# A change to a kernel

A Trainium2 kernel in raw Bass. Each change is traced through the code before it is run; then its result is given, and at the end why.

## The inputs

From the reference program:

~~~python
kernel_name = 'mk_metaformer_d2_conv_nhwc512_r4_a82363'
~~~

The reference program's inputs, by name, type and shape:

~~~text
x: float32 [16, 16, 16, 128]
L0_conv_Wq: float32 [128, 64]
L0_conv_bq: float32 [64]
L0_conv_Wk: float32 [128, 64]
L0_conv_bk: float32 [64]
L0_conv_Wv: float32 [128, 64]
L0_conv_bv: float32 [64]
L0_conv_Wr: float32 [64, 128]
L0_conv_br: float32 [128]
L0_ffn_Wg: float32 [128, 8]
L0_ffn_W1: float32 [8, 128, 512]
L0_ffn_b1: float32 [8, 512]
L0_ffn_W2: float32 [8, 512, 128]
L0_ffn_b2: float32 [8, 128]
L1_conv_kernel: float32 [3, 3, 16, 128]
L1_conv_bias: float32 [128]
L1_ffn_W1: float32 [512, 128]
L1_ffn_b1: float32 [512]
L1_ffn_W2: float32 [512, 512]
L1_ffn_b2: float32 [512]
L1_ffn_W3: float32 [128, 512]
L1_ffn_b3: float32 [128]
~~~

## The kernel

This version passes the check below. Parts that the changes do not touch are left out, as marked.

~~~python
from contextlib import ExitStack
import concourse.bass as bass
from concourse import mybir
F32 = mybir.dt.float32
F16 = mybir.dt.float16
BF16 = mybir.dt.bfloat16
ACT = mybir.ActivationFunctionType
ALU = mybir.AluOpType
AX = mybir.AxisListType
B, HW, C = 16, 16, 128
NPOS = HW * HW
TOK = B * NPOS
TILE = 512
IPT = TILE // NPOS
NT = TOK // TILE
PAIRS = NT // 2
QT = TILE // 128
DIM = 64
NE, HID = 8, 512
MC = HID // 128
TAPS = 9
PAD = HW + 2
STEPS = NPOS - 1
DT = 1.0 / STEPS
SUM = 4 * B
FULL = 6 * B
SCALE_V = 2.0 ** 8
SCALE_Y = 2.0 ** 18
SCALE_U = 2.0 ** 16
COEF = (DT / 2, DT, DT / 6)
COEF_OF = (0, 0, 1, 2)
LN_CONV, LN_TOK = 1e-6, 1e-5
GROUPS = NT * NE
SPG = 2
# ... lines 35 to 43 stand in the diff
S_STAT = S_TAIL + 1
S_CONV = S_STAT + 2 * NT
S_OUT = S_CONV + 2 * B
CONV_START = 4
CONV_PER_SLOT = (2, 2, 3, 3, 2, 2, 3, 2, 2, 2, 2, 2)
OGB = 4
OG = B // OGB
S_PLAIN = S_OUT + OG
# ... lines 52 to 54 left out
def build(nc, scores, x, wkq, wv, wr, bkq, bv, br, wg, w1, b1, w2, b2, ck, cb, r1, r2, r3, r3n, rb1, rb2, rb3, ident,
          iota, sel_e, out):
    ctx = ExitStack()
    with ctx:
        def sb(name, shape, dt=F32):
            return ctx.enter_context(nc.sbuf_tensor(name, shape, dt))
        def sem(name):
            return ctx.enter_context(nc.semaphore(name))
        X = sb("X", [128, TOK])
        N = sb("N", [128, TOK])
        ONES = sb("ONES", [128, 128])
        ID = sb("ID", [128, 128])
        D4 = sb("D4", [128, 4, TILE])
        SQ4 = sb("SQ4", [128, 4, TILE])
# ... lines 69 to 75 left out
        KQ = D
        V = sb("V", [DIM, 2, TILE])
# ... lines 78 to 96 left out
        W1HL, W2HL = sb("W1HL", [128, 2 * NE * HID], F16), sb("W2HL", [128, 2 * NE * HID], F16)
# ... lines 98 to 100 left out
        B1 = sb("B1", [128, NE * MC])
        B2 = sb("B2", [128, NE])
        B1E, B2E = sb("B1E", [128, MC]), sb("B2E", [128, 1])
# ... lines 104 to 108 left out
        G16 = G[:, 0:2048].bitcast(F16).rearrange("p (h m n) -> p h m n", h=2, m=MC)
# ... lines 110 to 115 left out
        NHL = sb("NHL", [128, TOK])
        W1F = NHL[:, :]
        NH = NHL[:, 0:TOK // 2].bitcast(F16)
        NL = NHL[:, TOK // 2:TOK].bitcast(F16)
# ... lines 120 to 122 left out
        NPF, NPH, NPL = (a.rearrange("p (y x) -> p y x", y=PAD) for a in
                         (G[:, 0:PADDED], G[:, PADDED:3 * PADDED // 2].bitcast(F16),
                          G[:, 3 * PADDED // 2:2 * PADDED].bitcast(F16)))
        CKH, CKL = sb("CKH", [128, TAPS * 128], F16), sb("CKL", [128, TAPS * 128], F16)
        PNH, PNL = sb("PNH", [128, PT], F16), sb("PNL", [128, PT], F16)
# ... lines 128 to 130 left out
        PGH = SQ[:, 0, :].bitcast(F16)[:, 0:2 * MC * PT].rearrange("p (a n) -> p a n", a=2)
        PGL = SQ[:, 1, :].bitcast(F16)[:, 0:2 * MC * PT].rearrange("p (a n) -> p a n", a=2)
        PACC = SD[:, 0, :].rearrange("p (e n) -> p e n", e=NE)
        PMO = sb("PMO", [128, PT])
        RH2, RL2 = sb("RH2", [128, MC, MC, 128], F16), sb("RL2", [128, MC, MC, 128], F16)
        RH3, RL3 = sb("RH3", [128, MC, 128], F16), sb("RL3", [128, MC, 128], F16)
        RHU = sb("RHU", [128, 3, MC, MC, 128], F16)
        RLU = sb("RLU", [128, 3, MC, MC, 128], F16)
        IDU, IDV = sb("IDU", [128, 128], BF16), sb("IDV", [128, 128], BF16)
        RB1, RB2 = sb("RB1", [128, MC]), sb("RB2", [128, MC])
        RB3, RB3D = sb("RB3", [128, 1]), sb("RB3D", [128, 1])
        G0 = sb("G0", [128, MC])
        CW = sb("CW", [128, MC, B])
        CI = sb("CI", [128, 4, MC, 2, B], F16)
# ... lines 145 to 150 stand in the diff
        Y = sb("Y", [128, B])
        YB = sb("YB", [128, B])
        UNSCALE = sb("UNSCALE", [128, B])
        HA, HB = sb("HA", [128, MC, 2, B], F16), sb("HB", [128, MC, 2, B], F16)
        HSS = sb("HSS", [128, MC, 2, B], F16)
        XIN = N[:, :].rearrange("p (t q c) -> p t q c", t=NT, q=QT)
        YS = N[:, :].rearrange("p (b s) -> p b s", b=B)
# ... lines 158 to 164 stand in the diff
        x_tr, x_c = sem("x_tr"), sem("x_c")
        ln_mean, ln_dev, ln_sq, ln_var, ln_log, ln_sd, ln_out = (
            sem("ln_" + k) for k in ("mean", "dev", "sq", "var", "log", "sd", "out"))
        at_pk, at_pv, at_kq, at_v, at_mk, at_mv, at_exp = (sem("at_" + k) for k in ("pk", "pv", "kq", "v", "mk", "mv", "exp"))
        at_tr, at_tk, at_prod, at_rp, at_gd, at_gds = (sem("at_" + k) for k in ("tr", "tk", "prod", "rp", "gd", "gds"))
        at_o, at_ot, at_y, at_x = (sem("at_" + k) for k in ("o", "ot", "y", "x"))
        g_l, g_v, g_e, g_ss, g_st, g_stc, g_sc = (sem("g_" + k) for k in ("l", "v", "e", "ss", "st", "stc", "sc"))
        pm_n, pm_s, pm_h, pm_g, pm_hi, pm_lo, pm_w, pm_e, pm_x, pm_ln, cv_p = (
            sem("pm_" + k) for k in ("n", "s", "h", "g", "hi", "lo", "w", "e", "x", "ln", "conv"))
        n_hi, n_lo, st_out, sc_in = (sem(k) for k in ("n_hi", "n_lo", "st_out", "sc_in"))
        mo_h, mo_hi, mo_f, mo_lo, mo_acc, mo_y, mo_x = (sem("mo_" + k) for k in ("h", "hi", "f", "lo", "acc", "y", "x"))
        b1e, b2e = sem("b1e"), sem("b2e")
        st_mean, st_dev, st_sq, st_var = (sem("st_" + k) for k in ("mean", "dev", "sq", "var"))
        cn_v, cn_s, cn_f, cn_h, cn_l, np_zero = (sem(k) for k in ("cn_v", "cn_s", "cn_f", "cn_h", "cn_l", "np_zero"))
        cv_p2, cv_y, cv_x = sem("cv_p2"), sem("cv_y"), sem("cv_x")
# ... lines 180 to 186 stand in the diff
            return bass.ts(2 * i + par, TILE)
        SMALL = [(WKQ[:, :], wkq), (WV[:, :], wv), (WR[:, :], wr), (BKQ[:, :], bkq),
                 (BV[:, :], bv), (BR[:, :], br), (WG[:, :], wg), (B1[:, :], b1), (B2[:, :], b2),
                 (CB[:, :], cb), (IOTA[:, :], iota), (SELE[:, :, :], sel_e)]
        ODE = [(RB1[:, :], rb1), (RB2[:, :], rb2), (RB3[:, :], rb3), (R1K[:, :], r1), (R2F, r2), (R3F, r3), (R3N, r3n)]
        flat_w, quarters = "p e m n -> p (e m n)", "p (q n) -> p q n"
        def quarter(q):
            parts = [(W1H.rearrange(flat_w), W1L.rearrange(flat_w), W1F, SCALE_M),
                     (W2H.rearrange(flat_w), W2L.rearrange(flat_w), W2F, SCALE_M),
                     (RH2[:].rearrange(flat_w), RL2[:].rearrange(flat_w), R2F, SCALE_V),
                     (RH3[:].rearrange("p m n -> p (m n)"), RL3[:].rearrange("p m n -> p (m n)"), R3F, DT / 6 * SCALE_Y),
                     (CKH[:, :], CKL[:, :], CK[:, :, :].rearrange("p t n -> p (t n)"), SCALE_C)]
            return [(*(a.rearrange(quarters, q=4)[:, bass.ds(q, 1)] for a in p[:3]), p[3]) for p in parts]
        def fused_quarter(q):
            return [(*(a[:, c, bass.ds(q, 1)].rearrange("p k m n -> p k (m n)") for a in (RHU, RLU)),
                     W13F[:, bass.ds(q, 1)], SCALE_U * COEF[c]) for c in range(3)]
# ... lines 203 to 209 left out
        def count(s, j, layer, h):
            return 16 * s + 4 * j + 2 * layer + h + 1
# ... lines 212 to 220 left out
        def moe_round(step, expert, i, late=True):
            def beside(slot):
                if late:
# ... lines 224 to 227 left out
        def moe_tail(step, expert):
            step(S_TAIL, False, lambda slot: expert(GROUPS - 1, slot + SLOTS))
        @block.sync
        def _(sp):
            sp.dma_start(ID[:, :], ident).then_inc(id_in, 16)
            for t in range(NT):
                sp.dma_start(XIN[:, t], x[t * TILE:(t + 1) * TILE, :].rearrange("(q p) c -> p q c", p=128)).then_inc(x_in[t], 16)
            for dst, src in SMALL:
                sp.dma_start(dst, src).then_inc(w_in, 16)
            for dst, src in ODE:
                sp.dma_start(dst, src).then_inc(rk_in, 16)
# ... lines 239 to 260 left out
        def _(gp):
            nc.gpsimd.memset(CK[:, :, :], 0.0).then_inc(ck_zero, 1)
            g = nc.gpsimd
            gp.wait_ge(rk_in, 16 * len(ODE))
            gp.wait_ge(mw_in, 32)
            gp.wait_ge(ck_in, 16 * 8)
            for q in range(4):
                for hi, _lo, src, scale in quarter(q):
                    t = g.tensor_scalar(hi, src, scale, None, ALU.mult)
# ... lines 270 to 281 stand in the diff
            def gelu_low(i, m):
                gp.wait_ge(mo_f, MC * i + m + 1)
                g.tensor_tensor(GL[:, m], GF[:, m % 2], GH[:, m], ALU.subtract).then_inc(mo_lo, 1)
            def add(i):
                gp.wait_ge(mo_y, PIECES * (i + 1))
                tok = bass.ts(i // NE if isinstance(i, int) else gp.snap(i // NE), TILE)
                g.tensor_tensor(X[:, tok], X[:, tok], TMP, ALU.add).then_inc(mo_x, 1)
# ... lines 289 to 314 stand in the diff
                g.tensor_tensor(X[:, tok], X[:, tok], TMPC, ALU.add).then_inc(cv_x, 1)
            gp.wait_ge(cv_x, B)
# ... lines 317 to 325 stand in the diff
        @block.tensor
        def _(pe):
            mm = nc.tensor.matmul
            def layer_norm(p, beside):
                def mean(t):
                    mm(PS[t][:, :], ONES[:, :], X[:, bass.ts(t, TILE)], start=True, stop=True).then_inc(ln_mean, 1)
                for t in range(NT // 2):
                    mean(t)
                for t in range(NT):
                    pe.wait_ge(ln_sq, NT * p + t + 1)
                    mm(PS[t][:, :], ONES[:, :], SQ4[:, t % 4], start=True, stop=True).then_inc(ln_var, 1)
# ... lines 337 to 341 left out
            for t in range(NT):
# ... lines 343 to 345 left out
                for q in range(QT):
                    tr = nc.tensor.transpose(PA[t % 2][:, bass.ts(q, 128)], XIN[:, t, q], ID[:, :])
# ... lines 348 to 350 left out
            def fuse(half):
                if half == 0:
                    pe.wait_ge(rk_in, 16 * len(ODE))
                    pe.wait_ge(ln_log, NT // 2)
                    for k in range(MC):
                        t = mm(PS[k][:, :], R3N[:, bass.ts(k, 128)], R1K[:, :], start=True, stop=True)
# ... lines 357 to 359 left out
            def project(i):
                for par in range(2):
                    mm(PS[4 + par][:, :], WKQ[:, :], N[:, tile(i, par)], start=True, stop=True).then_inc(at_pk, 1)
                for par in range(2):
                    mm(PS[6 + par][0:DIM, :], WV[:, :], N[:, tile(i, par)], start=True, stop=True).then_inc(at_pv, 1)
            def attention_round(i, nxt=True):
                for par in range(2):
                    pe.wait_ge(at_exp, 2 * i + par + 1)
                    for q in range(QT):
                        t = nc.tensor.transpose(PA[par][:, bass.ts(q, 128)], KQ[:, par, bass.ts(q, 128)], ID[:, :])
# ... lines 370 to 372 left out
                for par in range(2):
                    pe.wait_ge(at_tk, 2 * i + par + 1)
                    for b in range(IPT):
                        for h in range(2):
                            t = mm(PB[par][0:DIM, bass.ts(b, DIM)], TK[:, par, 2 * b + h, 0:DIM],
                                   TK[:, par, 2 * b + h, DIM:128], start=(h == 0), stop=(h == 1))
                    t.then_inc(at_gd, 1)
                for par in range(2):
                    pe.wait_ge(at_gds, 2 * i + par + 1)
                    for b in range(IPT):
                        t = mm(PA[par][:, bass.ts(b, NPOS)], GD[:, par, b], V[:, par, bass.ts(b, NPOS)],
                               start=True, stop=True)
                    t.then_inc(at_o, 1)
                for par in range(2):
                    pe.wait_ge(at_ot, 2 * i + par + 1)
                    mm(PB[par][:, :], WR[:, :], OT[:, par], start=True, stop=True).then_inc(at_y, 1)
# ... lines 389 to 395 left out
            def logits(half):
                if half == 0:
                    pe.wait_ge(w_lo, 4)
                    pe.wait_ge(ln_log, NT + NT // 2)
                    for m in range(MC):
                        t = mm(PS[1][:, m:m + 1], R1K[:, bass.ts(m, 128)], RB3[:, :], start=(m == 0), stop=(m == MC - 1))
                    t.then_inc(rk_g0, 1)
                for t in range(NT // 2 * half, NT // 2 * (half + 1)):
                    pe.wait_ge(ln_out, NT + t + 1)
                    for n in range(QT * t, QT * (t + 1)):
                        r = mm(PS[0][:, bass.ts(n, NE)], N[:, bass.ts(n, 128)], WG[:, :], start=True, stop=True)
# ... lines 407 to 409 left out
            def turn(half):
                for b in range(B):
                    t = nc.tensor.transpose(PS[4 + b // 4][0:NE, bass.ts(b % 4, 128)], GP[:, 2 * b + half], ID[:, :])
                    if b % 4 == 3:
                        t.then_inc(g_st, 1)
            pe.wait_ge(g_ss, 1)
            turn(0)
            pe.wait_ge(g_stc, 4)
            for e in range(NE):
                t = mm(PS[3][:, bass.ts(e, PT)], SELE[:, e], STC[:, :], start=True, stop=True)
# ... lines 420 to 422 left out
            def down(e):
                pe.wait_ge(pm_lo, e + 1)
                acc = PS[2][:, bass.ts(e, PT)]
                for m in range(MC):
                    c = bass.ts(m, PT)
                    mm(acc, W2H[:, e, m], PGH[:, e % 2, c], start=(m == 0), stop=False)
                    mm(acc, W2L[:, e, m], PGH[:, e % 2, c], start=False, stop=False)
                    t = mm(acc, W2H[:, e, m], PGL[:, e % 2, c], start=False, stop=(m == MC - 1))
                t.then_inc(pm_w, 1)
            for e in range(NE):
                if e >= 2:
                    pe.wait_ge(pm_g, e - 1)
                for m in range(MC):
                    h = PS[e % 2][:, bass.ts(m, PT)]
                    mm(h, W1H[:, e, m], PNH[:, :], start=True, stop=False)
                    mm(h, W1L[:, e, m], PNH[:, :], start=False, stop=False)
                    t = mm(h, W1H[:, e, m], PNL[:, :], start=False, stop=True)
# ... lines 440 to 446 left out
            mm(PA[0][:, 0:PT], ONES[:, :], XP[:, :], start=True, stop=True).then_inc(ln_mean, 1)
            pe.wait_ge(ln_sq, 2 * NT + 1)
            mm(PB[0][:, 0:PT], ONES[:, :], SQ[:, 0, 0:PT], start=True, stop=True).then_inc(ln_var, 1)
            pe.wait_ge(ck_in, 16 * 8)
            pe.wait_ge(pm_ln, 1)
            for n in range(SUB):
                y, x_ = n // 2, n % 2
                t = mm(PA[1][:, 0:B], CK[:, 3 * (y + 1) + x_ + 1], corners(PMO[:, :])[:, :, y, x_],
# ... lines 455 to 457 left out
            mm(PA[0][:, 0:B], ONES[:, :], X1[:, :], start=True, stop=True).then_inc(ln_mean, 1)
            pe.wait_ge(ln_sq, 2 * NT + 2)
            mm(PB[0][:, 0:B], ONES[:, :], SQ[:, 0, 0:B], start=True, stop=True).then_inc(ln_var, 1)
            pe.wait_ge(rk_y, 1)
            for m in range(MC):
                t = mm(PS[3][:, bass.ts(m, B)], R1K[:, bass.ts(m, 128)], Y[:, :], start=(m == 0), stop=(m == MC - 1))
            t.then_inc(rk_u0, 1)
            PP, PK = (PS[0:2], PS[2:4]), PS[4]
            W = 2 * 2 * B
# ... lines 467 to 473 stand in the diff
                        for k in ks:
                            mm(out[m // 2][:, 2 * B * (m % 2):2 * B * (m % 2) + B], lo[:, k, m], src[:, k, 0],
                               start=False, stop=False)
                def high(ks, ms, stop):
                    for m in ms:
                        for k in ks:
                            t = mm(out[m // 2][:, bass.ts(m % 2, 2 * B)], hi[:, k, m], src[:, k], start=False,
                                   stop=(stop and m % 2 == 1 and k == 3))
                    return t
                pe.wait_ge(rk_hi, count(s, j, lay, 0))
                low((0, 1), range(MC))
# ... lines 485 to 491 stand in the diff
                pe.wait_ge(rk_lo, count(s, j, lay, 1))
                high((2, 3), (0, 1), True).then_inc(rk_p, 1)
                high((1,), (3,), False)
# ... lines 495 to 506 stand in the diff
                    pe.wait_ge(mo_y, PIECES * g)
                for lay, m, k in PE_ORDER[slot] if slot < SLOTS else ():
                    if lay == 0:
                        if k == 0 and m >= 2:
                            pe.wait_ge(mo_f, MC * g + m - 1)
                        w = (W1L if k == 1 else W1H)
                        v = (NL if k == 2 else NH)[:, bass.ts(g // NE, TILE)]
# ... lines 514 to 523 left out
                    t = mm(out[:, :], w, v, start=start, stop=stop)
                    if k == 2 and lay == 0:
                        t.then_inc(mo_h, 1)
                    elif stop:
                        t.then_inc(mo_acc, 1)
            def keep_clock():
                mm(PS[7][:, :], CKH[:, 0:128], CKL[:, 0:TILE], start=True, stop=True)
            def statistics(t, slot):
                if 4 <= slot < 11 or slot == SLOTS - 1:
                    keep_clock()
                if slot < 4:
                    r = mm(PS[5][:, bass.ts(slot, 128)], ONES[:, :], X[:, bass.ds(t * TILE + 128 * slot, 128)],
# ... lines 536 to 539 left out
                if 0 <= q < 4:
                    if q == 0:
                        pe.wait_ge(st_sq, t + 1)
                    r = mm(PS[6][:, bass.ts(q, 128)], ONES[:, :], SQ[:, 0, bass.ts(q, 128)], start=True, stop=True)
                    if q == 3:
                        r.then_inc(st_var, 1)
            def conv(t, slot):
# ... lines 547 to 550 left out
                for n in range(begin, begin + CONV_PER_SLOT[c]) if c >= 0 else ():
# ... lines 552 to 557 left out
                    r = mm(PS[5][:, 0:NPOS], (CKL if k == 1 else CKH)[:, bass.ts(tap, 128)],
                           (NPL if k == 2 else NPH)[:, dy:dy + HW, dx:dx + HW], start=(n == 0), stop=(n == 3 * TAPS - 1))
                    if n == 3 * TAPS - 1:
                        r.then_inc(cv_p2, 1)
            def step(s, first, beside=lambda slot: None, r=0):
                for j in range(4):
# ... lines 564 to 588 stand in the diff
            pe.wait_ge(n_lo, 1)
            pe.wait_ge(g_sc, 8)
            step(0, True)
            moe_round(step, expert, -1, late=False)
            with pe.Fori(0, GROUPS - 1) as i:
                moe_round(step, expert, i)
# ... lines 595 to 600 left out
            with pe.Fori(0, B) as t:
                for r in range(2):
                    step(S_CONV + 2 * t + r, False, lambda slot, t=t: conv(t, slot), r)
            def give(i, slot):
                keep_clock()
                q = slot - 2
                if 0 <= q < OGB:
                    if q == 0:
                        pe.wait_ge(o_s, i + 1)
                    r = nc.tensor.transpose(PS[5][:, bass.ts(q, 128)], FIRST_SUM[:, q], ID[:, :])
                    if q == OGB - 1:
                        r.then_inc(o_tr, 1)
                if slot == 7:
                    pe.wait_ge(o_c, i + 1)
            with pe.Fori(0, OG) as i:
                step(S_OUT + i, False, lambda slot, i=i: give(i, slot))
# ... lines 617 to 624 stand in the diff
                    t = nc.tensor.transpose(PS[i][:, bass.ts(q, 128)], second_sum(i)[:, q], ID[:, :])
                t.then_inc(o_tr, 1)
        @block.scalar
        def _(act):
            A = nc.scalar.activation
            def layer_norm(p, eps):
# ... lines 631 to 701 left out
            for e in range(NE):
# ... lines 703 to 705 left out
                for m in range(MC):
                    c = bass.ts(m, PT)
                    t = A(PGF[:, e % 2, c], PS[e % 2][:, c], ACT.Gelu, bias=B1[:, MC * e + m:MC * e + m + 1], scale=1.0 / SCALE_M)
# ... lines 709 to 721 left out
            def expert(g, slot):
                first = isinstance(g, int) and g == 0
                if slot in ACT_ORDER:
                    m, full = ACT_ORDER[slot]
# ... lines 726 to 728 left out
                    else:
                        act.wait_ge(mo_h, MC * g + m + 1)
                        if m == 0:
                            act.wait_ge(b1e, g + 1)
                            if not first:
                                act.wait_ge(mo_acc, g)
                    A(GF[:, m % 2] if full else GH[:, m], PS[5 + m % 2][:, :], ACT.Gelu,
                      bias=B1E[:, m:m + 1], scale=1.0 / SCALE_M).then_inc(mo_f if full else mo_hi, 1)
            def statistics(t, slot):
                if slot == 10:
                    act.wait_ge(st_dev, t + 1)
                    A(SQ[:, 0], DD[:, bass.ts(t, TILE)], ACT.Square).then_inc(st_sq, 1)
                if slot == 14:
                    act.wait_ge(st_var, t + 1)
                    nc.scalar.copy(LV[:, bass.ts(t, TILE)], PS[6][:, :]).then_inc(cn_v, 1)
# ... lines 744 to 752 left out
            def step(s, first, beside=lambda slot: None, r=0):
                for j in range(4):
                    for lay, hi, scale in ((0, HA, SCALE_U), (1, HB, SCALE_V)):
                        for h in range(2):
                            act.wait_ge(rk_r, count(s, j, lay, h))
                            src, full = (PSUM[:, 2 * lay + h, c:c + 2 * B].rearrange("p (m b) -> p m b", m=2) for c in (SUM, FULL))
                            A(hi[:, 2 * h:2 * h + 2, 0], src, ACT.Tanh, scale=1.0 / scale).then_inc(rk_hi, 1)
                            A(full, src, ACT.Tanh, scale=1.0 / scale).then_inc(rk_f, 1)
                        beside(8 * r + 2 * j + lay)
            act.wait_ge(w_lo, 4)
            step(0, True)
            moe_round(step, expert, -1, late=False)
# ... lines 765 to 775 left out
            with act.Fori(0, B) as t:
                for r in range(2):
                    step(S_CONV + 2 * t + r, False, lambda slot, t=t: conv(t, slot), r)
# ... lines 779 to 782 left out
            with act.Fori(0, OG) as i:
                step(S_OUT + i, False, lambda slot, i=i: give(i, slot))
            with act.Fori(S_PLAIN, STEPS) as s:
# ... lines 786 to 790 left out
        def _(dve):
            v = nc.vector
            TT, TS, STT = v.tensor_tensor, v.tensor_scalar, v.scalar_tensor_tensor
            def layer_norm(p):
                for i in range(NT // 4):
                    for k in range(4):
                        dve.wait_ge(ln_mean, NT * p + 4 * i + k + 1)
                        TT(D4[:, k], X[:, bass.ts(4 * i + k, TILE)], PS[4 * i + k][:, :], ALU.subtract).then_inc(ln_dev, 1)
                    for k in range(4):
                        dve.wait_ge(ln_sd, NT * p + 4 * i + k + 1)
                        TT(N[:, bass.ts(4 * i + k, TILE)], D4[:, k], SQ4[:, k], ALU.mult).then_inc(ln_out, 1)
# ... lines 802 to 808 left out
            def maxima(i, which):
                src, done, at_m = ((KQ, at_kq, at_mk), (V, at_v, at_mv))[which]
                for par in range(2):
                    dve.wait_ge(done, 2 * i + par + 1)
                    v.tensor_reduce(NM[:, par, bass.ts(which, IPT)], src[0:DIM, par].rearrange("p (b n) -> p b n", b=IPT),
                                    AX.X, ALU.max, negate=True).then_inc(at_m, 1)
            def attention_round(i, nxt=True):
                if nxt:
                    maxima(i + 1, 0)
                for par in range(2):
                    dve.wait_ge(at_rp, 2 * i + par + 1)
                    dve.wait_ge(at_gd, 2 * i + par + 1)
                    for b in range(IPT):
                        t = TS(GD[:, par, b, 0:DIM], PB[par][0:DIM, bass.ts(b, DIM)], RP[:, par, b:b + 1], None, ALU.mult)
                    t.then_inc(at_gds, 1)
                for hi, lo, src, scale in fused_quarter(i):
                    t = TS(hi, src, scale, None, ALU.mult)
# ... lines 826 to 834 left out
            def residual(i):
                for par in range(2):
                    dve.wait_ge(at_y, 2 * i + par + 1)
                    STT(X[:, tile(i, par)], PB[par][:, :], BR[:, :], X[:, tile(i, par)], ALU.add, ALU.add).then_inc(at_x, 1)
            def low_halves(i):
                dve.wait_ge(w_hi, i + 1)
                for hi, lo, src, scale in quarter(i):
                    STT(lo, src, scale, hi, ALU.mult, ALU.subtract)
                dve.wait_ge(u_hi, i + 1)
                for hi, lo, src, scale in fused_quarter(i):
                    t = STT(lo, src, scale, hi, ALU.mult, ALU.subtract)
                t.then_inc(w_lo, 1)
            def reciprocals(i):
                for par in range(2):
                    dve.wait_ge(at_exp, 2 * i + par + 1)
                    TT(RP[:, par], SE[:, par, 0:IPT], SE[:, par, IPT:2 * IPT], ALU.mult).then_inc(at_prod, 1)
# ... lines 851 to 856 left out
            dve.wait_ge(w13_out, MC)
            with dve.Fori(0, PAIRS - 1) as i:
                attention_round(i)
            attention_round(PAIRS - 1, False)
            dve.wait_ge(at_x, NT)
# ... lines 862 to 884 stand in the diff
                ins.then_inc(g_v, 1)
                dve.wait_ge(g_v, links[0])
            ALL = [128, NT * QT, NE]
            def wide(k):
                return GR[:, k].unsqueeze(2).to_broadcast(ALL)
# ... lines 890 to 893 left out
            link(TT(GA[:, :, :], LOGITS, wide(0), ALU.subtract))
            dve.wait_ge(g_e, 1)
            link(v.tensor_reduce(GR[:, 1], GP[:, :, :], AX.X, ALU.add))
            link(v.reciprocal(GR[:, 1], GR[:, 1]))
            link(TT(GP[:, :, :], GP[:, :, :], wide(1), ALU.mult))
            link(v.tensor_reduce(GR[:, 2], GP[:, :, :], AX.X, ALU.max))
            link(TT(GA[:, :, :], GP[:, :, :], wide(2), ALU.is_lt))
            link(STT(GA[:, :, :], GA[:, :, :], float(NE), IO, ALU.mult, ALU.add))
            link(v.tensor_reduce(GR[:, 3], GA[:, :, :], AX.X, ALU.min))
            link(TT(GO[:, :, :], IO, wide(3), ALU.is_equal))
            link(STT(GQ[:, :, :], GO[:, :, :], -2.0, GP[:, :, :], ALU.mult, ALU.add))
            link(v.tensor_reduce(GR[:, 4], GQ[:, :, :], AX.X, ALU.max))
            link(TT(GA[:, :, :], GQ[:, :, :], wide(4), ALU.is_lt))
            link(STT(GA[:, :, :], GA[:, :, :], float(NE), IO, ALU.mult, ALU.add))
            link(v.tensor_reduce(GR[:, 5], GA[:, :, :], AX.X, ALU.min))
            link(TT(GQ[:, :, :], IO, wide(5), ALU.is_equal))
            link(TT(GO[:, :, :], GO[:, :, :], GQ[:, :, :], ALU.add))
            link(STT(GR[:, 6], GR[:, 2], 1e-6, GR[:, 4], ALU.add, ALU.add))
            link(v.reciprocal(GR[:, 6], GR[:, 6]))
            link(TS(GR[:, 6], GR[:, 6], 1.0 / SCALE_M, None, ALU.mult))
            link(TT(GP[:, :, :], GP[:, :, :], GO[:, :, :], ALU.mult))
            TT(GP[:, :, :], GP[:, :, :], wide(6), ALU.mult).then_inc(g_ss, 1)
# ... lines 916 to 921 stand in the diff
                    dve.wait_ge(pm_w, e - 1)
# ... lines 923 to 928 stand in the diff
            dve.wait_ge(pm_e, 1)
            dve.wait_ge(pm_s, 1)
            TT(PACC, PACC, PS[3][:, :].rearrange("p (e n) -> p e n", e=NE), ALU.mult).then_inc(pm_e, 1)
            dve.wait_ge(pm_e, 2)
            v.tensor_reduce(PMO[:, :], PACC.rearrange("p e n -> p n e"), AX.X, ALU.add).then_inc(pm_e, 1)
            dve.wait_ge(pm_e, 3)
            TT(corners(XP[:, :]), corner(X[:, :]), corners(PMO[:, :]), ALU.add).then_inc(pm_x, 1)
            for n, (width, src, out) in enumerate(((PT, XP, PMO), (B, X1, Y))):
                dve.wait_ge(ln_mean, 2 * NT + n + 1)
                dve.wait_ge(pm_x, n + 1)
                TT(D[:, 0, 0:width], src[:, :], PA[0][:, 0:width], ALU.subtract).then_inc(ln_dev, 1)
                dve.wait_ge(ln_sd, 2 * NT + n + 1)
                TT(out[:, :], D[:, 0, 0:width], SD[:, 0, 0:width], ALU.mult).then_inc(pm_ln if n == 0 else rk_y, 1)
                if n == 0:
                    dve.wait_ge(cv_p, 1)
                    STT(X1[:, :], PA[1][:, 0:B], CB[:, :], corners(XP[:, :])[:, :, 0, 0], ALU.add, ALU.add).then_inc(pm_x, 1)
            dve.wait_ge(rk_y, 1)
            TS(YB[:, :], Y[:, :], SCALE_Y, None, ALU.mult)
            dve.wait_ge(rk_u0, 1)
            TT(US[:, :].rearrange("p (m b) -> p m b", m=MC), PS[3][:, 0:MC * B].rearrange("p (m b) -> p m b", m=MC),
               RB1[:, :].unsqueeze(2).to_broadcast([128, MC, B]), ALU.add).then_inc(rk_us, 1)
            dve.wait_ge(rk_us, 14)
            US3 = US[:, :].rearrange("p (m b) -> p m b", m=MC)
            v.tensor_copy(AI[:, :, 0], US3).then_inc(rk_us, 1)
            dve.wait_ge(rk_us, 15)
            TT(AI[:, :, 1], US3, AI[:, :, 0], ALU.subtract).then_inc(rk_ai, 1)
            BOTH = PSUM[:, 0:2, SUM:SUM + 2 * B]
            FULLB = PSUM[:, 2:4, FULL:FULL + 2 * B]
            def quad(a):
                if len(a.shape) == 2:
                    return a.rearrange("p (h m b) -> p h m b", h=2, m=2)
                if a.shape[1] == 2:
# ... lines 961 to 967 stand in the diff
                    dve.wait_ge(mo_f, MC * g + MC)
                    v.tensor_copy(B1E[:, :], B1[:, bass.ts((g + 1) % NE, MC)]).then_inc(b1e, 1)
                h = slot - ACC_SLOT
                if 0 <= h < PIECES:
                    if h == 0:
                        dve.wait_ge(b2e, g + 1)
                        dve.wait_ge(mo_acc, g + 1)
                        dve.wait_ge(sc_in, 16 * g + 16)
                    c = bass.ts(h, TILE // PIECES)
                    STT(TMP[:, c], PS[7][:, c], B2E[:, :], SC[:, c], ALU.add, ALU.mult).then_inc(mo_y, 1)
                if slot == SCALE_SLOT and not last:
                    dve.wait_ge(mo_y, PIECES * (g + 1))
                    dve.wait_ge(mo_x, g + 1)
                    v.tensor_copy(B2E[:, :], B2[:, bass.ds((g + 1) % NE, 1)]).then_inc(b2e, 1)
            def statistics(t, slot):
                if slot in (3, 4, 7, 9):
# ... lines 984 to 986 left out
                    tok = bass.ds(t * TILE + 128 * q, 128)
                    r = TT(DD[:, tok], X[:, tok], PS[5][:, bass.ts(q, 128)], ALU.subtract)
                    if q == 3:
                        r.then_inc(st_dev, 1)
            def conv(t, slot):
                if slot in (1, 2):
# ... lines 993 to 996 left out
                    src = [a.rearrange("p (y x) -> p y x", y=8) for a in
                           (DD[:, bass.ds(t * NPOS + 128 * q, 128)], SD[:, 0, bass.ts(q, 128)])]
                    r = TT(NPF[:, 1 + y:9 + y, 1:HW + 1], src[0], src[1], ALU.mult)
                    if q == 1:
                        r.then_inc(cn_f, 1)
            def summed_low():
                TT(quad(HSS[:, :, 1]), quad(SF), quad(HSS[:, :, 0]), ALU.subtract).then_inc(rk_hs, 1)
# ... lines 1004 to 1010 stand in the diff
                        for h in range(2):
                            bank = PSUM[:, 2 * lay + h]
                            dve.wait_ge(rk_p, count(s, j, lay, h))
# ... lines 1014 to 1022 stand in the diff
                        for h in range(2):
                            dve.wait_ge(rk_f, count(s, j, lay, h))
                            full = PSUM[:, 2 * lay + h, FULL:FULL + 2 * B].rearrange("p (m b) -> p m b", m=2)
                            sl = slice(2 * h, 2 * h + 2)
                            TT(hi[:, sl, 1], full, hi[:, sl, 0], ALU.subtract).then_inc(rk_lo, 1)
# ... lines 1028 to 1056 stand in the diff
            with dve.Fori(0, GROUPS - 1) as i:
                moe_round(step, expert, i)
            moe_tail(step, expert)
            with dve.Fori(0, NT) as t:
                for r in range(2):
                    step(S_STAT + 2 * t + r, False, lambda slot, t=t: statistics(t, slot), r)
            with dve.Fori(0, B) as t:
                for r in range(2):
                    step(S_CONV + 2 * t + r, False, lambda slot, t=t: conv(t, slot), r)
            with dve.Fori(S_OUT, STEPS) as s:
                step(s, False)
# ... lines 1068 to 1073 stand in the diff
                TT(second_sum(i), half_images(X, i, 1), half_images(N, i, 1), ALU.add).then_inc(o_s, 1)
def kernel(**inputs):
    import numpy as np
    import concourse.bacc as bacc
    from concourse.bass_utils import run_bass_kernel_spmd
    f = {k: np.asarray(a) for k, a in inputs.items()}
# ... lines 1080 to 1110 left out
    scores = nc.dram_tensor("scores", (GROUPS, TILE), F32).ap()
# ... lines 1112 to 1114 left out
~~~

## The check

Each version is built for the chip and then run in the instruction-level simulator with its race detector on. The run must end, and the outputs must be finite and agree with the reference within bounds. A version can fail by a data race, a semaphore race, a deadlock, NaN or inf, wrong values, a read of memory that it has not written, or a refusal by the build. The simulator fills memory that was never written with NaN and refuses most reads of bytes that still belong to an earlier tile.

## Change 1, to the kernel above

~~~diff
--- before.py
+++ after.py
@@ -35,9 +35,9 @@
 SLOTS = 8 * SPG
 SCALE_M = 2.0 ** 8
 PRODUCTS = [(layer, m, k) for layer in range(2) for m in range(MC) for k in range(3)]
-PER_SLOT = (1, 2, 2, 1, 1, 1, 2, 2, 2, 1, 2, 1, 1, 1, 2, 2)
+PER_SLOT = (0, 2, 2, 1, 2, 1, 2, 1, 2, 2, 2, 1, 2, 1, 2, 1)
 PE_ORDER = [PRODUCTS[sum(PER_SLOT[:n]):sum(PER_SLOT[:n + 1])] for n in range(SLOTS)]
-ACT_ORDER = {1: (0, False), 2: (0, True), 3: (1, False), 4: (1, True), 6: (2, False), 7: (2, True), 8: (3, False),
+ACT_ORDER = {2: (0, False), 3: (0, True), 4: (1, False), 5: (1, True), 6: (2, False), 7: (2, True), 8: (3, False),
              9: (3, True)}
 BIAS_SLOT, ACC_SLOT, PIECES, SCALE_SLOT = 12, SLOTS + 1, 4, SLOTS + 7
 S_TAIL = 1 + SPG * GROUPS
@@ -145,6 +145,7 @@
         R1K = sb("R1K", [128, HID])
         UI = sb("UI", [128, MC, 2, B], F16)
         AI = sb("AI", [128, MC, 2, B], F16)
+        UT = sb("UT", [128, MC, 2, B], F16)
         US = sb("US", [128, MC * B])
         VS = sb("VS", [128, MC * B])
         FS = sb("FS", [128, MC * B])
@@ -158,7 +159,7 @@
         PSUM = ctx.enter_context(nc.psum_tensor("PSUM", [128, 8, 512], F32))
         PS = [PSUM[:, i] for i in range(8)]
         PA, PB = PS[0:2], PS[2:4]
-        AF, SF = PS[4][:, MC * B:2 * MC * B], PS[4][:, 2 * MC * B:3 * MC * B]
+        SF = PS[4][:, 2 * MC * B:3 * MC * B]
         id_in, w_in, rk_in, mw_in, ck_in = (sem(k) for k in ("id_in", "w_in", "rk_in", "mw_in", "ck_in"))
         x_in = [sem(f"x_in{t}") for t in range(NT)]
         ck_zero, consts, w_hi, u_hi, w_lo = (sem(k) for k in ("ck_zero", "consts", "w_hi", "u_hi", "w_lo"))
@@ -180,7 +181,7 @@
         rk_13, w13_out, rk_g0, rk_us = sem("rk_13"), sem("w13_out"), sem("rk_g0"), sem("rk_us")
         rk_p, rk_r, rk_hi, rk_f, rk_lo = (sem("rk_" + k) for k in ("p", "r", "hi", "f", "lo"))
         rk_u0, rk_ai, rk_uh, rk_u = (sem("rk_" + k) for k in ("u0", "ai", "uh", "u"))
-        rk_s, rk_hs, rk_k, rk_y, rk_ys = (sem("rk_" + k) for k in ("s", "hs", "k", "y", "ys"))
+        rk_s, rk_hs, rk_k, rk_yd, rk_y, rk_ys = (sem("rk_" + k) for k in ("s", "hs", "k", "yd", "y", "ys"))
         o_s, o_tr, o_c, o_out = (sem("o_" + k) for k in ("s", "tr", "c", "out"))
         block = ctx.enter_context(nc.Block())
         def tile(i, par):
@@ -270,12 +271,18 @@
                 t.then_inc(w_hi, 1)
             gp.wait_ge(ln_out, 2 * NT)
             gp.wait_ge(w_lo, 4)
+            gp.wait_ge(g_ss, 1)
             g.tensor_copy(NH, N[:, :]).then_inc(n_hi, 1)
             gp.wait_ge(n_hi, 1)
-            g.tensor_tensor(NL, N[:, :], NH, ALU.subtract).then_inc(n_lo, 1)
+            for t in range(NT):
+                r = g.tensor_tensor(NL[:, bass.ts(t, TILE)], N[:, bass.ts(t, TILE)], NH[:, bass.ts(t, TILE)], ALU.subtract)
+            r.then_inc(n_lo, 1)
             gp.wait_ge(rk_y, 1)
             gp.wait_ge(n_lo, 1)
             nc.gpsimd.tensor_copy(YS[:, :, 0], Y[:, :]).then_inc(rk_ys, 1)
+            def base_low(s):
+                gp.wait_ge(rk_u, 4 * s + 3)
+                g.tensor_tensor(AI[:, :, 1], VS[:, :].rearrange("p (m b) -> p m b", m=MC), AI[:, :, 0], ALU.subtract).then_inc(rk_ai, 1)
             def store(s):
                 gp.wait_ge(rk_y, s + 1)
                 g.tensor_tensor(YS[:, :, bass.ds(s, 1)], YB[:, :].unsqueeze(2), UNSCALE[:, :].unsqueeze(2), ALU.mult).then_inc(rk_ys, 1)
@@ -289,26 +296,32 @@
             def moe_round(i, late=True):
                 s = SPG * (i + 1) + 1
                 gelu_low(i + 1, 0)
+                base_low(s)
                 if late:
                     add(i)
                 gelu_low(i + 1, 1)
                 store(s)
                 gelu_low(i + 1, 2)
                 gelu_low(i + 1, 3)
+                base_low(s + 1)
                 store(s + 1)
+            base_low(0)
             moe_round(-1, False)
             with gp.Fori(0, GROUPS - 1) as i:
                 moe_round(i)
+            base_low(S_TAIL)
             add(GROUPS - 1)
             store(S_TAIL)
             g.memset(NPH, 0.0).then_inc(np_zero, 1)
             g.memset(NPL, 0.0).then_inc(np_zero, 1)
             with gp.Fori(S_STAT, S_CONV) as s:
+                base_low(s)
                 store(s)
             with gp.Fori(0, B) as t:
                 gp.wait_ge(cn_h, t + 1)
                 g.tensor_tensor(inside(NPL), inside(NPF), inside(NPH), ALU.subtract).then_inc(cn_l, 1)
                 for r in range(2):
+                    base_low(S_CONV + 2 * t + r)
                     store(S_CONV + 2 * t + r)
                 gp.wait_ge(cv_y, t + 1)
                 tok = bass.ts(t, NPOS)
@@ -317,9 +330,11 @@
             gp.wait_ge(rk_ys, S_CONV)
             with gp.Fori(0, OG) as i:
                 g.tensor_tensor(FIRST_SUM, half_images(X, i, 0), half_images(N, i, 0), ALU.add).then_inc(o_s, 1)
+                base_low(S_OUT + i)
                 store(S_OUT + i)
                 gp.wait_ge(o_tr, i + 1)
             with gp.Fori(S_PLAIN, STEPS) as s:
+                base_low(s)
                 store(s)
             gp.wait_ge(rk_y, STEPS + 1)
             g.tensor_tensor(YS[:, :, STEPS], YB[:, :], UNSCALE[:, :], ALU.mult).then_inc(rk_ys, 1)
@@ -467,7 +482,7 @@
             def inject(lay, ident, what, start):
                 for h in range(2):
                     mm(PP[lay][h][:, 0:W], ident[:, :], what[:, 2 * h:2 * h + 2], start=start, stop=False)
-            def layer(s, j, lay, hi, lo, src, late):
+            def layer(s, j, lay, hi, lo, src):
                 out = PP[1 - lay]
                 def low(ks, ms):
                     for m in ms:
@@ -485,7 +500,6 @@
                 pe.wait_ge(rk_hi, count(s, j, lay, 1))
                 low((2, 3), (0, 1))
                 low((2,), (2,))
-                late()
                 pe.wait_ge(rk_lo, count(s, j, lay, 0))
                 high((0, 1), (0, 1, 2), False)
                 high((0,), (3,), False)
@@ -495,12 +509,13 @@
                 low((3,), (2,))
                 low((2, 3), (3,))
                 high((2, 3), (2, 3), True).then_inc(rk_p, 1)
-            def state_product(part):
+            def state_high():
                 for k in range(MC):
-                    t = mm(PK[:, 0:B], (RL3 if part == 1 else RH3)[:, k], HSS[:, k, part // 2],
-                           start=(part == 0 and k == 0), stop=(part == 2 and k == MC - 1))
-                if part == 2:
-                    t.then_inc(rk_k, 1)
+                    mm(PK[:, 0:2 * B], RH3[:, k], HSS[:, k], start=(k == 0), stop=False)
+            def state_low():
+                for k in range(MC):
+                    t = mm(PK[:, 0:B], RL3[:, k], HSS[:, k, 0], start=False, stop=(k == MC - 1))
+                t.then_inc(rk_k, 1)
             def expert(g, slot):
                 first = isinstance(g, int) and g == 0
                 if slot == SLOTS // 2 and not first:
@@ -564,25 +579,24 @@
                     if j or not first:
                         pe.wait_ge(rk_s, 4 * s + j)
                     inject(1, IDV, CI[:, 3], True)
-                    if j == 2 and not first:
-                        state_product(1)
                     beside(8 * r + 2 * j)
-                    layer(s, j, 0, RH2, RL2, HA, lambda: None)
+                    layer(s, j, 0, RH2, RL2, HA)
                     if j == 1 and not first:
                         pe.wait_ge(rk_hs, s)
-                        state_product(0)
+                        state_high()
                     if j == 2 and not first:
-                        state_product(2)
+                        state_low()
                     beside(8 * r + 2 * j + 1)
-                    pe.wait_ge(rk_u, 4 * s + j + 1)
-                    inject(0, IDU, CI[:, COEF_OF[j]], True)
                     if j < 3:
+                        pe.wait_ge(rk_u, 4 * s + j + 1)
+                        inject(0, IDU, CI[:, COEF_OF[j]], True)
                         inject(0, IDU, UI, False)
-                    def late(j=j):
-                        if j == 3:
-                            pe.wait_ge(rk_ai, s + 2)
-                            inject(0, IDU, AI, False)
-                    layer(s, j, 1, RHU[:, COEF_OF[j]], RLU[:, COEF_OF[j]], HB, late)
+                    else:
+                        pe.wait_ge(rk_ai, s + 2)
+                        inject(0, IDU, AI, True)
+                        pe.wait_ge(rk_u, 4 * s + 4)
+                        inject(0, IDU, UT, False)
+                    layer(s, j, 1, RHU[:, COEF_OF[j]], RLU[:, COEF_OF[j]], HB)
             pe.wait_ge(rk_ai, 1)
             for h in range(2):
                 mm(PP[0][h][:, 0:W], IDU[:, :], AI[:, 2 * h:2 * h + 2], start=True, stop=True).then_inc(rk_p, 1)
@@ -617,8 +631,8 @@
             with pe.Fori(S_PLAIN, STEPS) as s:
                 step(s, False, lambda slot: keep_clock())
             pe.wait_ge(rk_hs, STEPS)
-            for part in range(3):
-                state_product(part)
+            state_high()
+            state_low()
             for i in range(OG):
                 pe.wait_ge(o_s, OG + i + 1)
                 for q in range(OGB):
@@ -862,23 +876,25 @@
             layer_norm(1)
             dve.wait_ge(rk_g0, 1)
             dve.wait_ge(rk_in, 16 * len(ODE))
-            TS(IDU[:, :], ID[:, :], SCALE_U, None, ALU.mult)
-            TS(IDV[:, :], ID[:, :], SCALE_V, None, ALU.mult)
-            v.tensor_copy(B1E[:, :], B1[:, 0:MC]).then_inc(b1e, 1)
-            TS(B2[:, :], B2[:, :], SCALE_M, None, ALU.mult)
-            v.memset(UNSCALE[:, :], 1.0 / SCALE_Y)
-            TS(RB3D[:, :], RB3[:, :], DT * SCALE_Y, None, ALU.mult)
             v.tensor_copy(G0[:, :], PS[1][:, 0:MC]).then_inc(rk_us, 1)
-            dve.wait_ge(rk_us, 1)
-            v.tensor_copy(B2E[:, :], B2[:, 0:1]).then_inc(b2e, 1)
-            for n in range(4):
+            def identities():
+                dve.wait_ge(rk_us, 1)
+                TS(IDU[:, :], ID[:, :], SCALE_U, None, ALU.mult)
+                TS(IDV[:, :], ID[:, :], SCALE_V, None, ALU.mult)
+                v.tensor_copy(B1E[:, :], B1[:, 0:MC]).then_inc(b1e, 1)
+                TS(B2[:, :], B2[:, :], SCALE_M, None, ALU.mult)
+                v.memset(UNSCALE[:, :], 1.0 / SCALE_Y)
+                TS(RB3D[:, :], RB3[:, :], DT * SCALE_Y, None, ALU.mult)
+                v.tensor_copy(B2E[:, :], B2[:, 0:1]).then_inc(b2e, 1)
+            def constant(i):
+                n = (0, 1, 3, 2)[i]
                 src = (G0 if n < 3 else RB2)[:, :].unsqueeze(2).to_broadcast([128, MC, B])
                 TS(CW[:, :, :], src, COEF[n] if n < 3 else 1.0, None, ALU.mult).then_inc(rk_us, 1)
-                dve.wait_ge(rk_us, 2 + 3 * n)
+                dve.wait_ge(rk_us, 2 + 3 * i)
                 v.tensor_copy(CI[:, n, :, 0], CW[:, :, :]).then_inc(rk_us, 1)
-                dve.wait_ge(rk_us, 3 + 3 * n)
+                dve.wait_ge(rk_us, 3 + 3 * i)
                 TT(CI[:, n, :, 1], CW[:, :, :], CI[:, n, :, 0], ALU.subtract).then_inc(rk_us, 1)
-                dve.wait_ge(rk_us, 4 + 3 * n)
+                dve.wait_ge(rk_us, 4 + 3 * i)
             links = [0]
             def link(ins):
                 links[0] += 1
@@ -916,6 +932,7 @@
             v.tensor_copy(corners(PNH[:, :]), corner(N[:, :])).then_inc(pm_n, 1)
             dve.wait_ge(pm_n, 1)
             TT(corners(PNL[:, :]), corner(N[:, :]), corners(PNH[:, :]), ALU.subtract).then_inc(pm_n, 1)
+            identities()
             for e in range(NE):
                 dve.wait_ge(pm_g, e + 1)
                 if e >= 2:
@@ -923,6 +940,8 @@
                 v.tensor_copy(PGH[:, e % 2], PGF[:, e % 2]).then_inc(pm_hi, 1)
                 dve.wait_ge(pm_hi, e + 1)
                 TT(PGL[:, e % 2], PGF[:, e % 2], PGH[:, e % 2], ALU.subtract).then_inc(pm_lo, 1)
+                if 3 <= e < 7:
+                    constant(e - 3)
             dve.wait_ge(pm_w, NE)
             TT(PACC, PS[2][:, :].rearrange("p (e n) -> p e n", e=NE), B2[:, :].unsqueeze(2).to_broadcast([128, NE, PT]),
                ALU.add).then_inc(pm_e, 1)
@@ -961,7 +980,7 @@
                     return a.rearrange("p h (m b) -> p h m b", m=2)
                 return a.rearrange("p (h m) b -> p h m b", h=2)
             def two(a):
-                return a[:, :].rearrange("p (h n) -> p h n", h=2)
+                return a.rearrange("p (h n) -> p h n", h=2)
             def expert(g, slot):
                 last = isinstance(g, int) and g == GROUPS - 1
                 if slot == BIAS_SLOT and not last:
@@ -1004,7 +1023,10 @@
             def state(s):
                 dve.wait_ge(rk_k, s)
                 dve.wait_ge(rk_ys, s)
-                STT(YB[:, :], PS[4][:, 0:B], RB3D[:, :], YB[:, :], ALU.add, ALU.add).then_inc(rk_y, 1)
+                STT(YB[:, :], PS[4][:, 0:B], RB3D[:, :], YB[:, :], ALU.add, ALU.add).then_inc(rk_yd, 1)
+            def state_end(s):
+                dve.wait_ge(rk_yd, s)
+                TT(YB[:, :], PS[4][:, B:2 * B], YB[:, :], ALU.add).then_inc(rk_y, 1)
             def step(s, first, beside=lambda slot: None, r=0):
                 for j in range(4):
                     for lay, hi in ((0, HA), (1, HB)):
@@ -1014,9 +1036,6 @@
                             v.tensor_reduce(bank[:, SUM:SUM + 2 * B].rearrange("p (m b) -> p m b", m=2),
                                             bank[:, 0:4 * B].rearrange("p (m c b) -> p m b c", m=2, c=2),
                                             AX.X, ALU.add).then_inc(rk_r, 1)
-                        if lay == 1 and j == 3:
-                            dve.wait_ge(rk_u, 4 * s + 4)
-                            TT(quad(AI[:, :, 1]), quad(AF), quad(AI[:, :, 0]), ALU.subtract).then_inc(rk_ai, 1)
                         if lay == 0 and j == 0 and not first:
                             dve.wait_ge(rk_s, 4 * s)
                             summed_low()
@@ -1028,29 +1047,36 @@
                         if lay == 0:
                             if j == 0:
                                 TS(quad(UI[:, :, 0]), quad(BOTH), 1.0 / SCALE_U, None, ALU.mult).then_inc(rk_uh, 1)
-                                TS(two(VS), BOTH, -1.0 / 3.0 / SCALE_U, None, ALU.mult)
-                                dve.wait_ge(rk_uh, s + 1)
+                                STT(two(VS[:, :]), BOTH, -1.0 / 3.0 / SCALE_U, two(CW[:, :, :].rearrange("p m b -> p (m b)")), ALU.mult, ALU.add)
+                                dve.wait_ge(rk_uh, 2 * s + 1)
                                 STT(quad(UI[:, :, 1]), quad(BOTH), 1.0 / SCALE_U, quad(UI[:, :, 0]), ALU.mult,
                                     ALU.subtract).then_inc(rk_u, 1)
-                            elif j < 3:
-                                dve.wait_ge(rk_u, 4 * s + j)
-                                STT(two(VS), BOTH, j / 3.0 / SCALE_U, two(VS), ALU.mult, ALU.add).then_inc(rk_u, 1)
+                            elif j == 1:
+                                dve.wait_ge(rk_u, 4 * s + 1)
+                                STT(two(VS[:, :]), BOTH, 1.0 / 3.0 / SCALE_U, two(VS[:, :]), ALU.mult, ALU.add).then_inc(rk_u, 1)
+                            elif j == 2:
+                                dve.wait_ge(rk_u, 4 * s + 2)
+                                STT(quad(AI[:, :, 0]), quad(BOTH), 2.0 / 3.0 / SCALE_U, quad(VS[:, :]), ALU.mult, ALU.add)
+                                STT(two(VS[:, :]), BOTH, 2.0 / 3.0 / SCALE_U, two(VS[:, :]), ALU.mult, ALU.add).then_inc(rk_u, 1)
                             else:
-                                dve.wait_ge(rk_u, 4 * s + 3)
-                                STT(quad(AI[:, :, 0]), quad(BOTH), 1.0 / 3.0 / SCALE_U, quad(VS[:, :]), ALU.mult, ALU.add)
-                                STT(two(AF), BOTH, 1.0 / 3.0 / SCALE_U, two(VS), ALU.mult, ALU.add).then_inc(rk_u, 1)
+                                TS(quad(UT[:, :, 0]), quad(BOTH), 1.0 / 3.0 / SCALE_U, None, ALU.mult).then_inc(rk_uh, 1)
+                                dve.wait_ge(rk_uh, 2 * s + 2)
+                                STT(quad(UT[:, :, 1]), quad(BOTH), 1.0 / 3.0 / SCALE_U, quad(UT[:, :, 0]), ALU.mult,
+                                    ALU.subtract).then_inc(rk_u, 1)
                         else:
+                            if j == 2 and not first:
+                                state(s)
                             if j == 0:
-                                v.tensor_copy(two(FS), FULLB).then_inc(rk_s, 1)
+                                v.tensor_copy(two(FS[:, :]), FULLB).then_inc(rk_s, 1)
                             elif j < 3:
                                 dve.wait_ge(rk_s, 4 * s + j)
-                                STT(two(FS), FULLB, 2.0, two(FS), ALU.mult, ALU.add).then_inc(rk_s, 1)
+                                STT(two(FS[:, :]), FULLB, 2.0, two(FS[:, :]), ALU.mult, ALU.add).then_inc(rk_s, 1)
                             else:
                                 dve.wait_ge(rk_s, 4 * s + 3)
                                 TT(quad(HSS[:, :, 0]), quad(FULLB), quad(FS[:, :]), ALU.add)
-                                TT(two(SF), FULLB, two(FS), ALU.add).then_inc(rk_s, 1)
+                                TT(two(SF), FULLB, two(FS[:, :]), ALU.add).then_inc(rk_s, 1)
                             if j == 2 and not first:
-                                state(s)
+                                state_end(s)
                         beside(8 * r + 2 * j + lay)
             step(0, True)
             moe_round(step, expert, -1, late=False)
@@ -1068,6 +1094,7 @@
             dve.wait_ge(rk_s, 4 * STEPS)
             summed_low()
             state(STEPS)
+            state_end(STEPS)
             dve.wait_ge(cv_x, B)
             dve.wait_ge(rk_ys, STEPS + 1)
             for i in range(OG):
~~~

### Trace

1. Hunks in order.
- `PER_SLOT` and `ACT_ORDER` move the expert matmuls and Gelus among the 16 slots.
- A new SBUF tile `UT` [128, 4, 2, 16] fp16 (256 bytes per partition). `AF` in PSUM bank 4 is gone. New semaphore `rk_yd`.
- GpSimd: wait `g_ss` added, `NL` built in NT pieces, and `base_low(s)` writes `AI[:, :, 1]` and increments `rk_ai`.
- PE: `late` removed; `state_product` becomes `state_high`/`state_low`, writing bank 4 columns 0:32; the j = 3 injection is AI, then UT, into banks 0 and 1.
- DVE setup: `identities()` and `constant(i)` move into the expert prefix, and the position of the `rk_us` wait changes.
- DVE steps: `two` takes an AP; `state_end` added; VS now includes CW; AI high is written at j = 2; UT is written at j = 3; `state` comes before the FS work.

2. Slot tables. `PER_SLOT` sums 0+2+2+1+2+1+2+1+2+2+2+1+2+1+2+1 = 24 = 2·4·3, so every product is issued once. Layer 0 has 12 products. The cumulative counts are 0,2,4,5,7,8,10,11,13, so m = 0 ends in slot 2, m = 1 in slot 4, m = 2 in slot 6 and m = 3 in slot 8. ACT takes m = 0 at slots 2 and 3, m = 1 at 4 and 5, m = 2 at 6 and 7, and m = 3 at 8 and 9. PE needs `mo_f` ≥ 4g+1 for m = 2 at slot 5 (product 6 is in slot 4: cumulative before slot 4 is 5, so slot 4 holds products 5 and 6). Does PE at slot 4 wait for the full Gelu of m = 0, which is in ACT slot 3? Slot 3 precedes slot 4, so there is no cycle. Product 9 (m = 3) falls in slot 6 (products 8, 9) and needs the full Gelu of m = 1, in ACT slot 5. That closes too.

3. Integrator algebra. With U1 = U0 + h/2·k1, U2 = U0 + h/2·k2 and U3 = U0 + h·k3, the next U0 is (−U0 + U1 + 2U2 + U3)/3 + h/6·k4. The new VS is −U0/3 + CW at j = 0, + U1/3 at j = 1, + 2U2/3 at j = 2. UT carries U3/3. CW must hold the h/6 constant, since `inject(0, IDU, CI[:, 2])` is no longer made at j = 3. `constant` uses order (0, 1, 3, 2), so the last CW is n = 2, COEF[2] = DT/6. The values agree.

4. Counts. `rk_us`: G0 gives 1, four constants give 12, total 13, then US makes 14, matching `dve.wait_ge(rk_us, 14)`. Waits at i = 0 are 2, 3, 4; at i = 3 they are 11, 12, 13. `rk_uh` has two per step: waits 2s+1 and 2s+2. `rk_ai` is 1 initially and s+2 after `base_low(s)`; PE waits s+2. `rk_u` has one increment for each j: 4s+1 to 4s+4.

5. AI and VS reuse. GpSimd reads VS after `rk_u` ≥ 4s+3. DVE next writes VS at step s+1, j = 0, after `rk_p` from PE's layer (s, 3, 1), which follows PE's wait `rk_ai` ≥ s+2, hence GpSimd's read has ended. AI high at j = 2 is overwritten only after `rk_p` increments that follow the previous AI injection. Both close.

6. Bank 4. `state_high` streams HSS[:, k] as 2B columns, so columns 0:16 get high·high and 16:32 get high·low; `state_low` adds to 0:16. `state` adds the first range, `rk_yd` is waited, and `state_end` adds the second. SF starts at column 128. PE writes after `rk_hs` ≥ s, which follows DVE's SF read; DVE reads after `rk_k`. Ordered. SF is rewritten at j = 3, after `state_end` on the same queue, and PE's next bank-4 write needs the next `rk_hs`.

7. Banks 0 and 1 at j = 3. DVE, after its two `rk_lo` increments, executes `TS(quad(UT[:, :, 0]), quad(BOTH), ...)` and `STT(quad(UT[:, :, 1]), quad(BOTH), ...)`, reading `PSUM[:, 0:2, 64:96]`. PE executes `pe.wait_ge(rk_ai, s + 2)` and `inject(0, IDU, AI, True)`, writing columns 0:64 of banks 0 and 1. Does a wait put PE behind those reads? For j < 3, `pe.wait_ge(rk_u, 4 * s + j + 1)` does, because `rk_u` is incremented by the last BOTH reader. At j = 3 that wait is now after the AI injection.

8. Other orders for step 7. `rk_ai` = s+2 comes from `base_low(s)`, gated by `rk_u` ≥ 4s+3, a j = 2 increment. For s = 0: `rk_u` = 3 and `rk_ai` = 2 can both hold before U3 exists. PE's last wait in layer (s, 3, 0) shown is `rk_lo` count(s, 3, 0, 1), raised before the BOTH reads. `rk_s` ≥ 4s+3 is older still. Nothing printed orders the AI injection after the UT reads. The columns are disjoint, but the Trainium skill's PSUM page says that a different address in the same bank and quadrant still collides between a TensorE write and a VectorE read, and asks for guarding by bank. About a dozen matmuls stand between the `rk_lo` wait and the injection, so an actual overlap depends on time; the order is missing in any case.

9. `identities()`. It begins `dve.wait_ge(rk_us, 1)`, then `TS(B2[:, :], B2[:, :], SCALE_M, ...)`, a memset, the RB3D op, then `v.tensor_copy(B2E[:, :], B2[:, 0:1]).then_inc(b2e, 1)`. Is the B2 write complete before the B2E read? Before the change, the G0 copy came after the B2 scaling and its `rk_us` increment was waited immediately before the B2E copy. Now the G0 copy precedes all of them, and the wait says nothing about B2. TS(B2) carries no increment, and no wait separates it from its reader.

10. Hardware side of step 9. The VectorE page says that DRAIN does not make a same-engine read after write safe without a semaphore, although one intervening DVE op removed the staleness measured. Two ops intervene here, so a stale value is unlikely on silicon, but the dependency on `B2` has no semaphore. A detector that judges by semaphores sees an unordered write and read of the same bytes, on every schedule.

11. Remaining setup. IDU, IDV and RB3D have later DVE increments behind them that are waited on before PE or DVE use. G0 is read by `constant` after `rk_us` ≥ 1. The PACC read of B2 comes after waits on later DVE increments (`pm_hi`). `NL` pieces end in one `n_lo` increment on the last; readers of all pieces wait on it, and completion of one Pool instruction for earlier ones rests on each core working in order through its share. That closes.

12. Weighing. The arithmetic, slot order and counts hold, and no wait cycle appears. Two orderings were lost: the B2 to B2E read after write within DVE, met first and independent of timing, and the AI injection into banks 0 and 1 beside DVE's BOTH reads at j = 3 of step 0. Either is a report for the race detector. The forecast is a data race, most likely at the B2E copy.

Verdict before the run: it fails with a data race (chance of passing: 9 in 100).

### Result

The version failed with a data race.

~~~text
RaceCondition: Single-core race (core 0)
READ(B2) without proper synchronization with prior op WRITE(B2) which is DVE instruction #165, but this READ is only synchronized with DVE instructions through #160.
Prior Instruction I-7230 : DVE TensorScalarPtr out=[dt.float32@B2_set:[[8, 128], [1, 8]]] in=[dt.float32@B2_set:[[8, 128], [1, 8]], 256] op0=AluOpType.mult reverse0=False op1=AluOpType.bypass reverse1=False apply_transpose=False is_tensor_scalar_addr=False is_scalar_tensor_tensor=False is_tensor_tensor_scan=False negate_second_output=False 
Current Instruction I-7233 : DVE TensorCopy out=[dt.float32@B2E_set:[[1, 128], [1, 1]]] in=[dt.float32@B2_set:[[8, 128], [1, 1]]]  update:S[b2e]++1
~~~

## Trying a fix

Step 9 found it: `B2`'s scaling is DVE #165, and the `B2E` copy is synchronized only through #160, by count the `PNH` copy behind `pm_n`. A wait on an increment after the scaling is needed. The bank order that steps 7 and 8 miss is mended too.

~~~diff
--- before.py
+++ after.py
@@ -594,6 +594,6 @@
                     else:
                         pe.wait_ge(rk_ai, s + 2)
+                        pe.wait_ge(rk_u, 4 * s + 4)
                         inject(0, IDU, AI, True)
-                        pe.wait_ge(rk_u, 4 * s + 4)
                         inject(0, IDU, UT, False)
                     layer(s, j, 1, RHU[:, COEF_OF[j]], RLU[:, COEF_OF[j]], HB)
@@ -882,8 +882,9 @@
                 TS(IDU[:, :], ID[:, :], SCALE_U, None, ALU.mult)
                 TS(IDV[:, :], ID[:, :], SCALE_V, None, ALU.mult)
+                TS(B2[:, :], B2[:, :], SCALE_M, None, ALU.mult)
                 v.tensor_copy(B1E[:, :], B1[:, 0:MC]).then_inc(b1e, 1)
-                TS(B2[:, :], B2[:, :], SCALE_M, None, ALU.mult)
                 v.memset(UNSCALE[:, :], 1.0 / SCALE_Y)
                 TS(RB3D[:, :], RB3[:, :], DT * SCALE_Y, None, ALU.mult)
+                dve.wait_ge(b1e, 1)
                 v.tensor_copy(B2E[:, :], B2[:, 0:1]).then_inc(b2e, 1)
             def constant(i):
~~~

The `B1E` copy now follows the `B2` scaling on DVE, so `b1e` ≥ 1 covers both before `B2E` is copied; no count changes. With `rk_u` ≥ 4s+4 ahead of the AI injection, both `BOTH` reads at j = 3 precede PE's writes. DVE raises it without needing that injection, so no wait cycle appears. The remaining risk is a fault behind the first report, in the regrouped `PK` sums, the Pool order or left-out lines. Chance of passing: 76 in 100.

The patched version passed the check.

The run confirms that the patched version passes, with `B2E` read behind a wait; it was not run on a chip. The patch cures the fault. It gives up one overlap of the change: at j = 3 the AI injection no longer goes ahead of the UT work, since `rk_u` ≥ 4s+4 now precedes both. No run tested that hunk alone, so whether the check needs it is not proven.

## Why change 1 failed

The deciding rule is the message's: on DVE, a same-engine read after write needs a wait on a completion that covers the write, or an explicit drain between the two. The VectorE page of the Trainium skill agrees that the DRAIN after every DVE op is no substitute. In the passing kernel the `G0` copy followed the `B2` product, and its `rk_us` wait stood before the `B2E` copy, so it covered the product.

On a chip this pair would probably read right: the page measured that one intervening DVE op removes the staleness, and two intervene here. Not run.

The trace in hindsight. Step 9 decided it, and step 10 weighed the chip correctly. False in step 2: "PE needs `mo_f` ≥ 4g+1 for m = 2 at slot 5". Slots 0 to 3 hold 0+2+2+1 = 5 products, so slot 4 holds products 5 and 6, and the wait stands at slot 4, as the same step's bracket says; its conclusion stands.

Steps 7 and 8 named a second fault, the AI injection into banks 0 and 1 beside DVE's reads of `BOTH`. The failing run stopped earlier and did not test it, and the patched version no longer has it.

To carry over. When an instruction whose increment is waited on moves ahead of un-incremented DVE writes, check each later read of those writes, on any engine, for a wait on an increment of the write itself or of a DVE compute instruction or drain after it, or, for a read on DVE itself, for an explicit drain between the two.
